# Retuned division of the pair units among the reduction engines, and the gather-time arithmetic

A Trainium2 kernel in raw Bass, reviewed for correctness before it was run.

## The reference

~~~python
import numpy as np
import jax
import jax.numpy as jnp
def _softmax(x, axis=-1):
    return jax.nn.softmax(x, axis=axis)
def _gelu(x):
    return jax.nn.gelu(x, approximate=True)
def _silu(x):
    return jax.nn.silu(x)
def _sigmoid(x):
    return jax.nn.sigmoid(x)
def _layernorm(x, axis=-1, eps=1e-05):
    m = jnp.mean(x, axis=axis, keepdims=True)
    v = jnp.var(x, axis=axis, keepdims=True)
    return (x - m) / jnp.sqrt(v + eps)
def _scatter_add(tgt, idx, src, axis=0):
    return tgt.at[idx].add(src)
def _segment_sum(src, seg, n):
    return jax.ops.segment_sum(src, seg, n)
kernel_name = 'mk_dlrm_tower_d1_rec_r8_37bd3c'
def setup_inputs(seed: int=0):
    np.random.seed(seed)
    _w = jnp.asarray
    def _rec_inputs():
        import jax
        import jax.numpy as jnp
        _tk = jax.random.key(seed)
        dense_ctx = jax.random.normal(jax.random.fold_in(_tk, 190), (512, 16), jnp.float32)
        ids = jnp.stack([jax.random.randint(jax.random.fold_in(_tk, 200 + f), (512,), 0, v, jnp.int32) for f, v in enumerate([1250, 12500, 12500, 1250, 125000, 12500, 12500, 125000, 1250, 1000, 1250, 1000, 1250, 1250, 1250, 12500, 12500, 1250, 1250, 1250, 1000, 1000, 1250, 1250, 12500, 1000, 125000, 1250, 1000, 1250, 1250, 1250, 1250, 1000, 1250, 1250, 1000, 1000, 1000, 1000])], axis=1)
        tbl_0 = 0.05 * jax.random.normal(jax.random.fold_in(_tk, 500 + 0), (1250, 64), jnp.float32)
        tbl_1 = 0.05 * jax.random.normal(jax.random.fold_in(_tk, 500 + 1), (12500, 64), jnp.float32)
        tbl_2 = 0.05 * jax.random.normal(jax.random.fold_in(_tk, 500 + 2), (12500, 64), jnp.float32)
        tbl_3 = 0.05 * jax.random.normal(jax.random.fold_in(_tk, 500 + 3), (1250, 64), jnp.float32)
        tbl_4 = 0.05 * jax.random.normal(jax.random.fold_in(_tk, 500 + 4), (125000, 64), jnp.float32)
        tbl_5 = 0.05 * jax.random.normal(jax.random.fold_in(_tk, 500 + 5), (12500, 64), jnp.float32)
        tbl_6 = 0.05 * jax.random.normal(jax.random.fold_in(_tk, 500 + 6), (12500, 64), jnp.float32)
        tbl_7 = 0.05 * jax.random.normal(jax.random.fold_in(_tk, 500 + 7), (125000, 64), jnp.float32)
        tbl_8 = 0.05 * jax.random.normal(jax.random.fold_in(_tk, 500 + 8), (1250, 64), jnp.float32)
        tbl_9 = 0.05 * jax.random.normal(jax.random.fold_in(_tk, 500 + 9), (1000, 64), jnp.float32)
        tbl_10 = 0.05 * jax.random.normal(jax.random.fold_in(_tk, 500 + 10), (1250, 64), jnp.float32)
        tbl_11 = 0.05 * jax.random.normal(jax.random.fold_in(_tk, 500 + 11), (1000, 64), jnp.float32)
        tbl_12 = 0.05 * jax.random.normal(jax.random.fold_in(_tk, 500 + 12), (1250, 64), jnp.float32)
        tbl_13 = 0.05 * jax.random.normal(jax.random.fold_in(_tk, 500 + 13), (1250, 64), jnp.float32)
        tbl_14 = 0.05 * jax.random.normal(jax.random.fold_in(_tk, 500 + 14), (1250, 64), jnp.float32)
        tbl_15 = 0.05 * jax.random.normal(jax.random.fold_in(_tk, 500 + 15), (12500, 64), jnp.float32)
        tbl_16 = 0.05 * jax.random.normal(jax.random.fold_in(_tk, 500 + 16), (12500, 64), jnp.float32)
        tbl_17 = 0.05 * jax.random.normal(jax.random.fold_in(_tk, 500 + 17), (1250, 64), jnp.float32)
        tbl_18 = 0.05 * jax.random.normal(jax.random.fold_in(_tk, 500 + 18), (1250, 64), jnp.float32)
        tbl_19 = 0.05 * jax.random.normal(jax.random.fold_in(_tk, 500 + 19), (1250, 64), jnp.float32)
        tbl_20 = 0.05 * jax.random.normal(jax.random.fold_in(_tk, 500 + 20), (1000, 64), jnp.float32)
        tbl_21 = 0.05 * jax.random.normal(jax.random.fold_in(_tk, 500 + 21), (1000, 64), jnp.float32)
        tbl_22 = 0.05 * jax.random.normal(jax.random.fold_in(_tk, 500 + 22), (1250, 64), jnp.float32)
        tbl_23 = 0.05 * jax.random.normal(jax.random.fold_in(_tk, 500 + 23), (1250, 64), jnp.float32)
        tbl_24 = 0.05 * jax.random.normal(jax.random.fold_in(_tk, 500 + 24), (12500, 64), jnp.float32)
        tbl_25 = 0.05 * jax.random.normal(jax.random.fold_in(_tk, 500 + 25), (1000, 64), jnp.float32)
        tbl_26 = 0.05 * jax.random.normal(jax.random.fold_in(_tk, 500 + 26), (125000, 64), jnp.float32)
        tbl_27 = 0.05 * jax.random.normal(jax.random.fold_in(_tk, 500 + 27), (1250, 64), jnp.float32)
        tbl_28 = 0.05 * jax.random.normal(jax.random.fold_in(_tk, 500 + 28), (1000, 64), jnp.float32)
        tbl_29 = 0.05 * jax.random.normal(jax.random.fold_in(_tk, 500 + 29), (1250, 64), jnp.float32)
        tbl_30 = 0.05 * jax.random.normal(jax.random.fold_in(_tk, 500 + 30), (1250, 64), jnp.float32)
        tbl_31 = 0.05 * jax.random.normal(jax.random.fold_in(_tk, 500 + 31), (1250, 64), jnp.float32)
        tbl_32 = 0.05 * jax.random.normal(jax.random.fold_in(_tk, 500 + 32), (1250, 64), jnp.float32)
        tbl_33 = 0.05 * jax.random.normal(jax.random.fold_in(_tk, 500 + 33), (1000, 64), jnp.float32)
        tbl_34 = 0.05 * jax.random.normal(jax.random.fold_in(_tk, 500 + 34), (1250, 64), jnp.float32)
        tbl_35 = 0.05 * jax.random.normal(jax.random.fold_in(_tk, 500 + 35), (1250, 64), jnp.float32)
        tbl_36 = 0.05 * jax.random.normal(jax.random.fold_in(_tk, 500 + 36), (1000, 64), jnp.float32)
        tbl_37 = 0.05 * jax.random.normal(jax.random.fold_in(_tk, 500 + 37), (1000, 64), jnp.float32)
        tbl_38 = 0.05 * jax.random.normal(jax.random.fold_in(_tk, 500 + 38), (1000, 64), jnp.float32)
        tbl_39 = 0.05 * jax.random.normal(jax.random.fold_in(_tk, 500 + 39), (1000, 64), jnp.float32)
        _rk = jax.random.fold_in(_tk, 7)
        W_top1 = 0.0354441 * jax.random.normal(jax.random.fold_in(_tk, 801), (796, 512), jnp.float32)
        W_top2 = 0.0441942 * jax.random.normal(jax.random.fold_in(_tk, 802), (512, 256), jnp.float32)
        W_top3 = 0.0625 * jax.random.normal(jax.random.fold_in(_tk, 803), (256, 1), jnp.float32)
        b_top1 = jnp.zeros((512,), jnp.float32)
        b_top2 = jnp.zeros((256,), jnp.float32)
        return (dense_ctx, ids, tbl_0, tbl_1, tbl_2, tbl_3, tbl_4, tbl_5, tbl_6, tbl_7, tbl_8, tbl_9, tbl_10, tbl_11, tbl_12, tbl_13, tbl_14, tbl_15, tbl_16, tbl_17, tbl_18, tbl_19, tbl_20, tbl_21, tbl_22, tbl_23, tbl_24, tbl_25, tbl_26, tbl_27, tbl_28, tbl_29, tbl_30, tbl_31, tbl_32, tbl_33, tbl_34, tbl_35, tbl_36, tbl_37, tbl_38, tbl_39, W_top1, b_top1, W_top2, b_top2, W_top3)
    dense_ctx, ids, tbl_0, tbl_1, tbl_2, tbl_3, tbl_4, tbl_5, tbl_6, tbl_7, tbl_8, tbl_9, tbl_10, tbl_11, tbl_12, tbl_13, tbl_14, tbl_15, tbl_16, tbl_17, tbl_18, tbl_19, tbl_20, tbl_21, tbl_22, tbl_23, tbl_24, tbl_25, tbl_26, tbl_27, tbl_28, tbl_29, tbl_30, tbl_31, tbl_32, tbl_33, tbl_34, tbl_35, tbl_36, tbl_37, tbl_38, tbl_39, W_top1, b_top1, W_top2, b_top2, W_top3 = _rec_inputs()
    def _L0_rec_setup():
        import jax, jax.numpy as jnp
        import numpy as np
        B, N, E = (1024, 40, 64)
        P = N * (N - 1) // 2
        def _pair_indices(n):
            row, col = ([], [])
            for i in range(n - 1):
                for j in range(i + 1, n):
                    row.append(i)
                    col.append(j)
            return (np.asarray(row), np.asarray(col))
        key = jax.random.key(seed)
        k1, k2 = jax.random.split(key)
        inputs = jax.random.normal(k1, (B, N, E), dtype=jnp.float32)
        std = float(np.sqrt(2.0 / (E + E)))
        param = jax.random.normal(k2, (E, P, E), dtype=jnp.float32) * std
        return {'inputs': inputs, 'param': param}
    _L0_rec_all = _L0_rec_setup()
    _L0_rec_in = {k: v for k, v in _L0_rec_all.items() if k in ('param',)}
    del _L0_rec_all
    return {'dense_ctx': dense_ctx, 'ids': ids, 'tbl_0': tbl_0, 'tbl_1': tbl_1, 'tbl_2': tbl_2, 'tbl_3': tbl_3, 'tbl_4': tbl_4, 'tbl_5': tbl_5, 'tbl_6': tbl_6, 'tbl_7': tbl_7, 'tbl_8': tbl_8, 'tbl_9': tbl_9, 'tbl_10': tbl_10, 'tbl_11': tbl_11, 'tbl_12': tbl_12, 'tbl_13': tbl_13, 'tbl_14': tbl_14, 'tbl_15': tbl_15, 'tbl_16': tbl_16, 'tbl_17': tbl_17, 'tbl_18': tbl_18, 'tbl_19': tbl_19, 'tbl_20': tbl_20, 'tbl_21': tbl_21, 'tbl_22': tbl_22, 'tbl_23': tbl_23, 'tbl_24': tbl_24, 'tbl_25': tbl_25, 'tbl_26': tbl_26, 'tbl_27': tbl_27, 'tbl_28': tbl_28, 'tbl_29': tbl_29, 'tbl_30': tbl_30, 'tbl_31': tbl_31, 'tbl_32': tbl_32, 'tbl_33': tbl_33, 'tbl_34': tbl_34, 'tbl_35': tbl_35, 'tbl_36': tbl_36, 'tbl_37': tbl_37, 'tbl_38': tbl_38, 'tbl_39': tbl_39, 'W_top1': W_top1, 'b_top1': b_top1, 'W_top2': W_top2, 'b_top2': b_top2, 'W_top3': W_top3, 'L0_rec_param': _L0_rec_in['param']}
def reference(dense_ctx, ids, tbl_0, tbl_1, tbl_2, tbl_3, tbl_4, tbl_5, tbl_6, tbl_7, tbl_8, tbl_9, tbl_10, tbl_11, tbl_12, tbl_13, tbl_14, tbl_15, tbl_16, tbl_17, tbl_18, tbl_19, tbl_20, tbl_21, tbl_22, tbl_23, tbl_24, tbl_25, tbl_26, tbl_27, tbl_28, tbl_29, tbl_30, tbl_31, tbl_32, tbl_33, tbl_34, tbl_35, tbl_36, tbl_37, tbl_38, tbl_39, W_top1, b_top1, W_top2, b_top2, W_top3, L0_rec_param):
    import jax
    import jax.numpy as jnp
    def _L0_rec_ref(inputs, param):
        import jax, jax.numpy as jnp
        import numpy as np
        B, N, E = (1024, 40, 64)
        P = N * (N - 1) // 2
        def _pair_indices(n):
            row, col = ([], [])
            for i in range(n - 1):
                for j in range(i + 1, n):
                    row.append(i)
                    col.append(j)
            return (np.asarray(row), np.asarray(col))
        n = inputs.shape[1]
        rowidx, colidx = _pair_indices(n)
        p = inputs[:, rowidx]
        q = inputs[:, colidx]
        out = jnp.einsum('bie,fie,bif->bi', p, param, q)
        return out[:, None, :]
    e = jnp.stack([tbl_0[ids[:, 0]], tbl_1[ids[:, 1]], tbl_2[ids[:, 2]], tbl_3[ids[:, 3]], tbl_4[ids[:, 4]], tbl_5[ids[:, 5]], tbl_6[ids[:, 6]], tbl_7[ids[:, 7]], tbl_8[ids[:, 8]], tbl_9[ids[:, 9]], tbl_10[ids[:, 10]], tbl_11[ids[:, 11]], tbl_12[ids[:, 12]], tbl_13[ids[:, 13]], tbl_14[ids[:, 14]], tbl_15[ids[:, 15]], tbl_16[ids[:, 16]], tbl_17[ids[:, 17]], tbl_18[ids[:, 18]], tbl_19[ids[:, 19]], tbl_20[ids[:, 20]], tbl_21[ids[:, 21]], tbl_22[ids[:, 22]], tbl_23[ids[:, 23]], tbl_24[ids[:, 24]], tbl_25[ids[:, 25]], tbl_26[ids[:, 26]], tbl_27[ids[:, 27]], tbl_28[ids[:, 28]], tbl_29[ids[:, 29]], tbl_30[ids[:, 30]], tbl_31[ids[:, 31]], tbl_32[ids[:, 32]], tbl_33[ids[:, 33]], tbl_34[ids[:, 34]], tbl_35[ids[:, 35]], tbl_36[ids[:, 36]], tbl_37[ids[:, 37]], tbl_38[ids[:, 38]], tbl_39[ids[:, 39]]], axis=1)
    z = _L0_rec_ref(e, L0_rec_param)
    z = z.reshape(z.shape[0], -1)
    h = jnp.concatenate([z, dense_ctx], axis=1)
    h = jnp.maximum(h @ W_top1 + b_top1, 0.0)
    h = jnp.maximum(h @ W_top2 + b_top2, 0.0)
    y = h @ W_top3
    return y
_drawn_inputs = setup_inputs
def setup_inputs(seed=0):
    import zlib
    import numpy as np
    out = dict(_drawn_inputs(seed))
    spreads = {'b_top1': (0.0, 0.1), 'b_top2': (0.0, 0.1)}
    factors = {}
    for name, (base, spread) in spreads.items():
        noise = np.random.default_rng([zlib.crc32(name.encode()), seed]).standard_normal(out[name].shape)
        drawn = base * np.exp(spread * noise) if base else spread * noise
        out[name] = jnp.asarray(drawn.astype(out[name].dtype))
    for name, factor in factors.items():
        out[name] = (out[name] * factor).astype(out[name].dtype)
    return out
~~~

## The kernel before

This version passed the check below.

~~~python
import concourse.bass as bass
from concourse import mybir
from contextlib import ExitStack
F32 = mybir.dt.float32
U32 = mybir.dt.uint32
ALU = mybir.AluOpType
ACT = mybir.ActivationFunctionType
AX_X = mybir.AxisListType.X
P = 128
BANK = 512
QUAD = 32
DENSE = 16
U_TILES = 3
W_SLOTS = 3
SLOTS = 8
T_LAG = 3
S_LAG = 4
V_LAG = 1
H_LAG = 5
GROUP_LAG = 3
PAIR_LAG = 2
TURN_BACK = 6
TURNS_BACK = [0, 0, 0, 0, 0, 0, 0, 0, 2, 2, 4, 4]
PAIRED_FROM = 12
GATHER_FIRST, GATHER_FROM, GATHER_STEP = 10, 6, 5
APART, LAYER_STEP = 3, 4
NO_SCALAR = 14
LAST_UNITS = 13
SHARES = [(0, 0.55, 0.35, 0.1, 0.0), (14, 0.42, 0.33, 0.0, 0.25)]
def cut_units(N, E, BB):
    owed = {by: 0.0 for by in "TSVH"}
    units, stretches = [], []
    total = 2 * sum((n - n % 2 + 2) // 4 * 2 - (n - n % 2) // 2 % 2 + n % 2 for n in range(N // 2))
    def add(**d):
        at = [x for x in SHARES if x[0] <= len(units)][-1][1:]
        for by, share in zip("TSVH", at):
            owed[by] += share
        if d["by"] != "C":
            owed[d["by"]] -= 1
        else:
            owed["T"] -= 1
        units.append(dict(d, q=len(stretches) - 1))
    for s in range(2):
        for n in range(N // 2):
            stretches.append({"s": s, "n": n, "first": len(units), "w": 0 if n % 2 == 0 else 3 * E})
            if n % 2:
                add(s=s, n=n, by="C")
            many = n - n % 2
            for m in range(0, many, 4):
                if many - m < 4:
                    add(s=s, n=n, by="T", m=m)
                    continue
                at = [x for x in SHARES if x[0] <= len(units)][-1][1:]
                last = n == N // 2 - 1 and (s == 1 or m + 8 > many - 4)
                if last or owed["T"] + at[0] >= 1:
                    add(s=s, n=n, by="T", m=m)
                    add(s=s, n=n, by="T", m=m + 2)
                else:
                    for c in range(2):
                        at = [x for x in SHARES if x[0] <= len(units)][-1][1:]
                        may = [by for by, share in zip("SVH", at[1:]) if share > 0 and (by != "S" or len(units) < total - NO_SCALAR and units[-1]["by"] != "S")]
                        by = max(may, key=lambda by: owed[by])
                        add(s=s, n=n, by=by, m=m, c=2 * s + c)
            stretches[-1]["end"] = len(units)
    assert len(units) == total
    for s in range(2):
        turned = [d for d in units if d["s"] == s and d["by"] in "TC"]
        groups = -(-len(turned) // (QUAD // 2))
        for x, d in enumerate(turned):
            at = groups * (QUAD // 2) - len(turned) + x
            d["g"], d["r"] = divmod(at, QUAD // 2)
        flat = {}
        for d in units:
            if d["s"] == s and d["by"] not in "TC":
                d["z"] = flat.setdefault((d["n"], d["m"]), DENSE + 16 * len(flat))
    return units, stretches
def group_counts(units, s):
    turned = 1 + max(d["g"] for d in units if d["s"] == s and d["by"] in "TC")
    flat = max([16 + d["z"] for d in units if d["s"] == s and d["by"] not in "TC"] + [0])
    return turned, flat
def cluster_pairs(n):
    a = 2 * n - 2
    return [((a, a + 1), (a + 1, a + 2)), ((a + 2, a + 3), (a + 3, a)), ((a + 2, a), (a + 3, a + 1))]
def tower_rows(N, E, BB):
    units = cut_units(N, E, BB)[0]
    rows = []
    for s in range(2):
        turned, flat = group_counts(units, s)
        at = [None] * (P * (turned + -(-flat // P)))
        for d in units:
            if d["s"] != s:
                continue
            if d["by"] in "TC":
                tiles = cluster_pairs(d["n"]) if d["by"] == "C" else [
                    tuple((2 * (d["m"] + x) + y, 2 * d["n"] + h) for y in range(2)) for h in range(2) for x in range(2)]
                for t, halves in enumerate(tiles):
                    for y, pair in enumerate(halves):
                        at[d["g"] * P + t * QUAD + 2 * d["r"] + y] = tuple(sorted(pair))
            else:
                for h in range(2):
                    for x in range(8):
                        at[turned * P + d["z"] + 8 * h + x] = (2 * d["m"] + x, 2 * d["n"] + h)
        for x in range(DENSE):
            at[turned * P + x] = x
        rows.append(at)
    return rows
def pairwise_tower_kernel(nc, dense_ctx, ids, tables, param, W_top1, b_top1, W_top2, b_top2, W_top3, out):
    B, N = ids.shape
    E = tables[0].shape[1]
    BB = B // P
    HALVES = 2
    PER = BB // HALVES
    PB = PER * P
    NC = N // 2
    H1, H2 = W_top2.shape
    M1, M2 = H1 // P, H2 // P
    ROOMS = 3
    assert 2 * E == P and BB == 4 and 2 * PB == BANK and N % 4 == 0 and dense_ctx.shape[1] == DENSE and M1 == 4 and M2 == 2
    units, stretches = cut_units(N, E, BB)
    NU, NQ = len(units), len(stretches)
    counts = [group_counts(units, s) for s in range(HALVES)]
    G = [t + -(-f // P) for t, f in counts]
    ZF = max(f for t, f in counts)
    def is_turned(u):
        return units[u]["by"] in "TC"
    def done_by(kinds, u):
        return sum(1 for x in units[:u + 1] if x["by"] in kinds)
    def rows_of(s, g):
        return P if g < counts[s][0] else min(P, counts[s][1] - (g - counts[s][0]) * P)
    def members(s, g):
        t = counts[s][0]
        return [u for u in range(NU) if units[u]["s"] == s and
                (units[u]["g"] == g if is_turned(u) else g >= t and units[u]["z"] // P == g - t)]
    def tiles_of(u):
        return range(3 if units[u]["by"] == "C" else 4)
    sum_at = {}
    waiting = [u for u in range(NU) if is_turned(u)]
    opened, closed_at = None, -GROUP_LAG
    for at in range(NU + 2 * SLOTS):
        now = []
        for u in waiting[:2]:
            group = (units[u]["s"], units[u]["g"])
            if at < u + T_LAG or group != opened and (now or at < closed_at + GROUP_LAG):
                break
            now.append(u)
            opened = group
            if u == [x for x in range(NU) if is_turned(x) and (units[x]["s"], units[x]["g"]) == group][-1]:
                closed_at = at
        if len(now) == 2 or now and (at >= now[0] + T_LAG + PAIR_LAG or closed_at == at):
            sum_at[at] = now
            waiting = waiting[len(now):]
        elif closed_at == at:
            closed_at = -GROUP_LAG
    summed_at = {u: at for at, us in sum_at.items() for u in us}
    def group_end(s, g):
        if g < counts[s][0]:
            return max(summed_at[u] for u in members(s, g))
        return max(u + {"S": S_LAG + 5, "V": V_LAG + 3, "H": H_LAG + 2}[units[u]["by"]] for u in members(s, g))
    bank_at = {}
    taken = set()
    def place(u, what, step=APART, down=False):
        apart = APART
        at = u
        while any(x in taken for x in range(at - apart + 1, at + apart)):
            at += -1 if down else 1
            if down and at < u - APART:
                at, apart = u, apart - 1
        taken.add(at)
        bank_at.setdefault(min(at, NU), []).append(what)
        return at + step
    turn_of = {}
    for q in range(1, NQ):
        s, n = stretches[q]["s"], stretches[q]["n"]
        at = stretches[q]["first"]
        if s == 1 or n >= PAIRED_FROM:
            if n % 2 == 0:
                turn_of[(s, n)] = turn_of[(s, n + 1)] = ("xx", s, n)
                place(min(at, stretches[q + 1]["first"] - 1) - TURN_BACK - (2 if s == 1 and n < 6 else 0), ("xx", s, n), down=True)
            continue
        turn_of[(s, n)] = ("x", s, n)
        at -= TURNS_BACK[n]
        bank_at.setdefault(at, []).append(("x", s, n))
        taken.add(at)
    turn_of[(0, 0)] = ("x", 0, 0)
    after = 0
    for g in sorted(range(counts[0][0], G[0]), key=lambda g: group_end(0, g)):
        after = place(max(after, group_end(0, g) + 1), ("group", 0, g))
    after = max(after, max(group_end(0, g) for g in range(G[0])) + 2)
    for m in range(M1):
        after = place(after, ("layer1", 0, m), LAYER_STEP)
    reload_after = after
    for m in range(M2):
        after = place(after, ("layer2", 0, m))
    after = place(after, ("layer3", 0, 0))
    def room(s, g):
        return g if s == 0 else (G[0] + g) % (max(G) + ROOMS)
    after = 0
    for g in sorted(range(counts[1][0], G[1]), key=lambda g: group_end(1, g)):
        after = place(max(after, group_end(1, g) + 1), ("group", 1, g))
        assert after - APART < NU
    bank_order = [("x", 0, 0)] + [e for u in range(NU + 1) for e in bank_at.get(u, [])]
    bank_count = {e: x + 1 for x, e in enumerate(bank_order)}
    emptied_at = {}
    for s in range(HALVES):
        for g in range(counts[s][0]):
            emptied_at.setdefault(group_end(s, g), []).append((s, g))
    zbank_order = [e for u in range(2 * NU) for e in emptied_at.get(u, [])]
    zbank_count = {e: x + 1 for x, e in enumerate(zbank_order)}
    for g in range(ROOMS, G[1]):
        assert g < counts[1][0] and group_end(1, g) > reload_after or g >= counts[1][0] and (
            [u for u in bank_at if ("group", 1, g) in bank_at[u]][0] >= reload_after)
    LAST = NU - LAST_UNITS
    take_at = {}
    after = LAST + 1
    for g in sorted(range(G[1]), key=lambda g: group_end(1, g) if g < counts[1][0] else max(u for u in bank_at if ("group", 1, g) in bank_at[u])):
        if g != counts[1][0] - 1:
            at = max(after, 2 + (group_end(1, g) if g < counts[1][0] else max(u for u in bank_at if ("group", 1, g) in bank_at[u])))
            take_at.setdefault(min(at, NU), []).append(g)
            after = at + 2
    first_taken = take_at[min(take_at)][0]
    def tile(u):
        return upsum[u % U_TILES if u < LAST else (LAST + 1 + (u - LAST) % 2) % U_TILES]
    def tile_before(u):
        return u - U_TILES if u < LAST else u - 2
    reduce_at = {}
    for u in range(NU):
        if units[u]["by"] in "VH":
            reduce_at.setdefault(min(u + (V_LAG if units[u]["by"] == "V" else H_LAG), NU - 1), []).append(u)
    gather_at = {}
    at = GATHER_FROM
    for s, n in [(0, n) for n in range(GATHER_FIRST, NC)] + [(1, n) for n in range(NC)]:
        for x in range(2):
            gather_at.setdefault(at + x * GATHER_STEP // 2, []).append((s, 2 * n + x))
        assert at + GATHER_STEP < [u for u in bank_at if turn_of[(s, n)] in bank_at[u]][0]
        at += GATHER_STEP
    with ExitStack() as ctx:
        def sb(name, shape, dt=F32):
            return ctx.enter_context(nc.sbuf_tensor(name, shape, dt))
        def ps(name, shape):
            return ctx.enter_context(nc.psum_tensor(name, shape, F32))
        def sem(name):
            return ctx.enter_context(nc.semaphore(name))
        WIDE = max(x["w"] + (x["n"] - x["n"] % 2) * P for x in stretches)
        rows_id = sb("rows_id", [P, BB, N], ids.dtype)
        emb = sb("emb", [P, BB, N, E])
        xT = sb("xT", [P, HALVES, NC, PB])
        w = sb("w", [P, W_SLOTS, WIDE])
        prod = sb("prod", [P, SLOTS, 2 * BANK])
        z = sb("z", [P, BB, ZF])
        zT = sb("zT", [P, max(G) + ROOMS, PB])
        w1 = sb("w1", [P, max(G), H1])
        w2 = sb("w2", [P, M1, H2])
        w3 = sb("w3", [P, M2])
        b1 = sb("b1", [P, M1])
        b2 = sb("b2", [P, M2])
        h1 = sb("h1", [P, M1, PB])
        h2 = sb("h2", [P, M2, PB])
        yT = sb("yT", [1, B])
        ident = sb("ident", [P, P])
        nil = sb("nil", [1, BANK])
        sel = sb("sel", [P, 2 * QUAD - 2])
        upsum = [ps(f"upsum{t}", [P, 2, BANK]) for t in range(U_TILES)]
        abank = ps("abank", [P, BANK])
        zbank = ps("zbank", [P, BANK])
        ids_in = sem("ids_in")
        weights_in = sem("weights_in")
        dense_in = sem("dense_in")
        w1_in = sem("w1_in")
        gathered = [[sem(f"gathered{s}_{n}") for n in range(NC)] for s in range(HALVES)]
        w_in = [sem(f"w_in{t}") for t in range(W_SLOTS)]
        ident_zero = sem("ident_zero")
        ident_ready = sem("ident_ready")
        sel_zero = sem("sel_zero")
        sel_ready = sem("sel_ready")
        u_ready = sem("u_ready")
        multiplied = sem("multiplied")
        halved = sem("halved")
        reduced_v = sem("reduced_v")
        reduced_s = sem("reduced_s")
        summed = sem("summed")
        zbank_free = sem("zbank_free")
        abank_full = sem("abank_full")
        abank_free = sem("abank_free")
        l1_done = sem("l1_done")
        h1_ready = sem("h1_ready")
        l2_done = sem("l2_done")
        h2_ready = sem("h2_ready")
        y_done = sem("y_done")
        y_ready = sem("y_ready")
        stored = sem("stored")
        WEIGHTS = 16 * 4
        def h1_home(m):
            return upsum[LAST % U_TILES][:, m // 2, m % 2 * PB:(m % 2 + 1) * PB]
        def slot(u):
            return prod[:, u % SLOTS, :]
        def z_view(u):
            d = units[u]
            return z[:, d["c"], d["z"]:d["z"] + 16]
        block = ctx.enter_context(nc.Block())
        @block.sync
        def _(sp):
            sp.dma_start(rows_id[:], ids.rearrange("(c p) f -> p c f", p=P)).then_inc(ids_in, 16)
            loads = [q for q in range(NQ) if stretches[q]["end"] > stretches[q]["first"]]
            at_param = {}
            at = 0
            for n in range(NC):
                at_param[n] = at
                at += (0 if n % 2 == 0 else 3 * E) + (n - n % 2) * P
            def load(x):
                d = stretches[loads[x]]
                cols = d["w"] + (d["n"] - d["n"] % 2) * P
                if x >= W_SLOTS:
                    sp.wait_ge(u_ready, stretches[loads[x - W_SLOTS]]["end"])
                sp.dma_start(w[:, x % W_SLOTS, 0:cols], param[:, at_param[d["n"]]:at_param[d["n"]] + cols]).then_inc(w_in[x % W_SLOTS], 16)
            for x in range(W_SLOTS):
                load(x)
            sp.dma_start(z[:, :, 0:DENSE], dense_ctx.rearrange("(c p) d -> p c d", p=P)).then_inc(dense_in, 16)
            reloaded = False
            for x in range(W_SLOTS, len(loads)):
                if x == W_SLOTS + 6:
                    sp.dma_start(b1[:], b_top1).then_inc(weights_in, 16)
                    sp.dma_start(b2[:], b_top2).then_inc(weights_in, 16)
                    sp.dma_start(w3[:], W_top3).then_inc(weights_in, 16)
                    sp.dma_start(w2[:], W_top2.rearrange("(m p) n -> p m n", p=P)).then_inc(weights_in, 16)
                    sp.dma_start(w1[:, 0:G[0], :], W_top1[0][:, 0:G[0], :]).then_inc(w1_in, 16)
                if not reloaded and stretches[loads[x - W_SLOTS]]["end"] > reload_after:
                    sp.wait_ge(abank_full, bank_count[("layer1", 0, M1 - 1)])
                    sp.dma_start(w1[:, 0:G[1], :], W_top1[1][:, 0:G[1], :]).then_inc(w1_in, 16)
                    reloaded = True
                load(x)
            assert reloaded
            sp.wait_ge(y_ready, 1)
            sp.dma_start(out.rearrange("b o -> o b"), yT[:]).then_inc(stored, 16)
            sp.wait_ge(stored, 16)
        @block.gpsimd
        def _(pool):
            pool.memset(ident[:], 0.0).then_inc(ident_zero, 1)
            pool.wait_ge(ident_zero, 1)
            pool.affine_select(out=ident[:], in_=ident[:], compare_op=ALU.not_equal, fill=1.0, base=0,
                               pattern=[[-1, P]], channel_multiplier=1).then_inc(ident_ready, 1)
            pool.wait_ge(ids_in, 16)
            def gather(s, f):
                for c in range(s * PER, (s + 1) * PER):
                    pool.indirect_dma_start(
                        emb[:, c, f, :], None, tables[f],
                        bass.IndirectOffsetOnAxis(ap=rows_id[:, c, f:f + 1].bitcast(U32), axis=0),
                    ).then_inc(gathered[s][f // 2], 16)
            for n in range(GATHER_FIRST):
                gather(0, 2 * n)
                gather(0, 2 * n + 1)
            for u in range(NU):
                for s, f in gather_at.get(u, []):
                    pool.wait_ge(multiplied, u)
                    gather(s, f)
                if units[u]["by"] == "H":
                    pool.wait_ge(multiplied, u + 1)
                    p = slot(u).rearrange("p (q h f) -> p q h f", h=2, f=E // 2)
                    pool.tensor_tensor(p[:, :, 0, :], p[:, :, 0, :], p[:, :, 1, :], ALU.add).then_inc(halved, 1)
        @block.tensor
        def _(pe):
            pe.wait_ge(ident_ready, 1)
            events = [0]
            opened = {}
            def take_abank():
                if events[0]:
                    pe.wait_ge(abank_free, events[0])
                events[0] += 1
            def turn_x(s, n, many):
                for x in range(many):
                    pe.wait_ge(gathered[s][n + x], 16 * 2 * PER)
                take_abank()
                for x in range(many):
                    for c in range(PER):
                        last = pe.transpose(abank[:, x * PB + c * P:x * PB + (c + 1) * P],
                                            emb[:, s * PER + c, 2 * (n + x):2 * (n + x) + 2, :].rearrange("p i e -> p (i e)"), ident[:])
                last.then_inc(abank_full, 1)
            def turn_group(s, g):
                us = members(s, g)
                if g == counts[s][0]:
                    pe.wait_ge(dense_in, 16)
                for kinds, done in (("VH", reduced_v), ("S", reduced_s)):
                    mine = [u for u in us if units[u]["by"] in kinds]
                    if mine:
                        pe.wait_ge(done, done_by(kinds, mine[-1]))
                take_abank()
                at = (g - counts[s][0]) * P
                for c in range(PER):
                    last = pe.transpose(abank[0:rows_of(s, g), c * P:(c + 1) * P],
                                        z[:, s * PER + c, at:at + rows_of(s, g)], ident[:])
                last.then_inc(abank_full, 1)
            def layer1(to, s, m, g, start, stop):
                return pe.matmul(to, w1[0:rows_of(s, g), g, m * P:(m + 1) * P], zT[0:rows_of(s, g), room(s, g), :], start=start, stop=stop)
            def take_group(g):
                if g == first_taken:
                    pe.wait_ge(w1_in, 32)
                    pe.wait_ge(multiplied, LAST - U_TILES + 1)
                if g < counts[1][0]:
                    pe.wait_ge(zbank_free, zbank_count[(1, g)])
                else:
                    pe.wait_ge(abank_free, bank_count[("group", 1, g)])
                for m in range(M1):
                    last = layer1(h1_home(m), 1, m, g, g == first_taken and m % 2 == 0, g == counts[1][0] - 1 and m % 2 == 1)
                    if g == counts[1][0] - 1 and m % 2 == 1:
                        last.then_inc(l1_done, 1)
            def fill_abank(what, s, m):
                if what in ("x", "xx"):
                    turn_x(s, m, len(what))
                    return
                if what == "group":
                    turn_group(s, m)
                    return
                take_abank()
                to = abank[:, 0:PB]
                if what == "layer1":
                    if m == 0:
                        pe.wait_ge(weights_in, WEIGHTS)
                        pe.wait_ge(w1_in, 16)
                        pe.wait_ge(zbank_free, max(zbank_count[(s, g)] for g in range(counts[s][0])))
                    for g in range(G[s]):
                        last = layer1(to, s, m, g, g == 0, g == G[s] - 1)
                if what == "layer2":
                    for x in range(M1):
                        last = pe.matmul(to, w2[:, x, m * P:(m + 1) * P], h1[:, x, :], start=(x == 0), stop=(x == M1 - 1))
                if what == "layer3":
                    for x in range(M2):
                        last = pe.matmul(abank[0:1, 0:PB], w3[:, x:x + 1], h2[:, x, :], start=(x == 0), stop=(x == M2 - 1))
                last.then_inc(abank_full, 1)
            def sum_unit(u):
                d = units[u]
                s, g = d["s"], d["g"]
                pe.wait_ge(multiplied, u + 1)
                mine = [x for x in members(s, g)]
                first = {t: [x for x in mine if t in tiles_of(x)][0] for t in range(4)}
                final = {t: [x for x in mine if t in tiles_of(x)][-1] for t in range(4)}
                if u == mine[0]:
                    if zbank_count[(s, g)] > 1:
                        pe.wait_ge(zbank_free, zbank_count[(s, g)] - 1)
                    else:
                        pe.wait_ge(sel_ready, 1)
                for t in tiles_of(u):
                    last = pe.matmul(zbank[t * QUAD:(t + 1) * QUAD, 0:PB], sel[:, QUAD - 2 - 2 * d["r"]:2 * QUAD - 2 - 2 * d["r"]],
                                     slot(u)[:, t * PB:(t + 1) * PB], start=(u == first[t]),
                                     stop=(u == final[t]))
                last.then_inc(summed, 1)
            def cluster(u):
                d = units[u]
                s, n = d["s"], d["n"]
                t = tile(u)
                lo, hi = slice(0, E), slice(E, 2 * E)
                ws = w[:, x_load % W_SLOTS, :]
                pe.matmul(t[0:E, 0, 0:PB], ws[hi, 0:E], xT[hi, s, n - 1, :], start=True, stop=True)
                pe.matmul(t[E:2 * E, 0, 0:PB], ws[lo, 0:E], xT[lo, s, n, :], start=True, stop=True)
                pe.matmul(t[0:E, 1, 0:PB], ws[lo, E:2 * E], xT[lo, s, n - 1, :], start=True, stop=True)
                pe.matmul(t[E:2 * E, 1, 0:PB], ws[hi, E:2 * E], xT[hi, s, n - 1, :], start=True, stop=True)
                pe.matmul(t[0:E, 0, PB:2 * PB], ws[hi, 2 * E:3 * E], xT[hi, s, n, :], start=True, stop=True)
                return pe.matmul(t[E:2 * E, 0, PB:2 * PB], ws[lo, 2 * E:3 * E], xT[lo, s, n - 1, :], start=True, stop=True)
            x_load = -1
            turn_x(0, 0, 1)
            for u in range(NU):
                d = units[u]
                for what, s, m in bank_at.get(u, []):
                    fill_abank(what, s, m)
                for g in take_at.get(u, []):
                    take_group(g)
                s, n = d["s"], d["n"]
                if u == stretches[d["q"]]["first"]:
                    x_load += 1
                    pe.wait_ge(abank_free, bank_count[turn_of[(s, n)]])
                    pe.wait_ge(w_in[x_load % W_SLOTS], 16 * (x_load // W_SLOTS + 1))
                if u >= U_TILES:
                    pe.wait_ge(multiplied, tile_before(u) + 1)
                if d["by"] == "C":
                    last = cluster(u)
                else:
                    base = stretches[d["q"]]["w"] + d["m"] * P
                    many = 2 if d["by"] == "T" else 1
                    for x in range(many):
                        for h in range(2):
                            rows = slice(h * E, (h + 1) * E)
                            if d["by"] == "T":
                                last = pe.matmul(tile(u)[:, h, x * PB:(x + 1) * PB],
                                                 w[rows, x_load % W_SLOTS, base + x * P:base + (x + 1) * P], xT[rows, s, n, :],
                                                 start=True, stop=True)
                            else:
                                at = (d["c"] - s * PER) * P
                                last = pe.matmul(tile(u)[:, h, :], xT[rows, s, n, at:at + P],
                                                 w[rows, x_load % W_SLOTS, base:base + BANK], start=True, stop=True)
                last.then_inc(u_ready, 1)
                for x in sum_at.get(u, []):
                    sum_unit(x)
            rest = [x for at in sorted(sum_at) if at >= NU for x in sum_at[at]]
            for x in rest[:-2]:
                sum_unit(x)
            for g in take_at.get(NU, []):
                take_group(g)
            for x in rest[-2:]:
                sum_unit(x)
            take_group(counts[1][0] - 1)
            last_tile = tile(NU - 1)
            for m in range(M1):
                pe.wait_ge(h1_ready, m + 1)
                for x in range(M2):
                    last = pe.matmul(last_tile[:, x, 0:PB], w2[:, m, x * P:(x + 1) * P], h1[:, m, :],
                                     start=(m == 0), stop=(m == M1 - 1))
                    if m == M1 - 1:
                        last.then_inc(l2_done, 1)
            for x in range(M2):
                pe.wait_ge(h2_ready, x + 1)
                last = pe.matmul(zbank[0:1, 0:PB], w3[:, x:x + 1], h2[:, x, :], start=(x == 0), stop=(x == M2 - 1))
            last.then_inc(y_done, 1)
        @block.vector
        def _(dve):
            dve.memset(nil[:], 0.0)
            dve.memset(sel[:], 0.0).then_inc(sel_zero, 1)
            dve.wait_ge(sel_zero, 1)
            dve.memset(sel[0:E, QUAD - 2:QUAD - 1], 1.0)
            dve.memset(sel[E:2 * E, QUAD - 1:QUAD], 1.0).then_inc(sel_ready, 1)
            def reduce(u):
                if units[u]["by"] == "H":
                    dve.wait_ge(halved, done_by("H", u))
                    v = slot(u).rearrange("p (q h f) -> p q h f", h=2, f=E // 2)[:, :, 0, :]
                else:
                    dve.wait_ge(multiplied, u + 1)
                    v = slot(u).rearrange("p (q f) -> p q f", f=E)
                dve.tensor_reduce(z_view(u), v, AX_X, ALU.add).then_inc(reduced_v, 1)
            for u in range(NU):
                d = units[u]
                s, n = d["s"], d["n"]
                if u >= SLOTS:
                    x = u - SLOTS
                    by = units[x]["by"]
                    if by in "TC":
                        dve.wait_ge(summed, done_by("TC", x))
                    elif by == "S":
                        dve.wait_ge(reduced_s, done_by("S", x))
                    else:
                        dve.wait_ge(reduced_v, done_by("VH", x))
                dve.wait_ge(u_ready, u + 1)
                t = tile(u)
                to = slot(u)
                if d["by"] == "C":
                    dve.tensor_tensor(to[:, 0:2 * PB], t[:, 0, :], xT[:, s, n - 1:n + 1, :].rearrange("p m b -> p (m b)"), ALU.mult)
                    dve.tensor_tensor(to[:, 2 * PB:3 * PB], t[:, 1, 0:PB], xT[:, s, n, :], ALU.mult).then_inc(multiplied, 1)
                else:
                    if d["by"] == "T":
                        f = xT[:, s:s + 1, d["m"]:d["m"] + 2, :].rearrange("p s m b -> p s (m b)")
                    else:
                        f = emb[:, d["c"]:d["c"] + 1, 2 * d["m"]:2 * d["m"] + 8, :].rearrange("p c j f -> p c (j f)")
                    dve.tensor_tensor(to.rearrange("p (h q) -> p h q", h=2), t[:], f.broadcast_to([P, 2, BANK]),
                                      ALU.mult).then_inc(multiplied, 1)
                for x in reduce_at.get(u, []):
                    reduce(x)
        @block.scalar
        def _(act):
            emptied = [0]
            events = [0]
            def empty_abank(what, s, m):
                events[0] += 1
                act.wait_ge(abank_full, events[0])
                if what == "x":
                    act.activation(xT[:, s, m, :], abank[:, 0:PB], ACT.Copy).then_inc(abank_free, 1)
                if what == "xx":
                    act.activation(xT[:, s, m:m + 2, :].rearrange("p m b -> p (m b)"), abank[:], ACT.Copy).then_inc(abank_free, 1)
                if what == "group":
                    act.activation(zT[0:rows_of(s, m), room(s, m), :], abank[0:rows_of(s, m), 0:PB], ACT.Copy).then_inc(abank_free, 1)
                if what == "layer1":
                    act.activation(h1[:, m, :], abank[:, 0:PB], ACT.Relu, bias=b1[:, m:m + 1]).then_inc(abank_free, 1)
                if what == "layer2":
                    act.activation(h2[:, m, :], abank[:, 0:PB], ACT.Relu, bias=b2[:, m:m + 1]).then_inc(abank_free, 1)
                if what == "layer3":
                    act.activation(yT[:, s * PB:(s + 1) * PB], abank[0:1, 0:PB], ACT.Copy).then_inc(abank_free, 1)
            def empty_zbank(s, g):
                emptied[0] += 1
                act.wait_ge(summed, done_by("TC", members(s, g)[-1]))
                act.activation(zT[:, room(s, g), :], zbank[:, 0:PB], ACT.Copy).then_inc(zbank_free, 1)
            def reduce(u):
                ring = slot(u)
                act.wait_ge(multiplied, u + 1)
                for x in range(16):
                    last = act.activation(ring[:, x * E:(x + 1) * E], ring[:, x * E:(x + 1) * E], ACT.Copy,
                                          accum_out=z_view(u)[:, x:x + 1])
                last.then_inc(reduced_s, 1)
            empty_abank("x", 0, 0)
            for u in range(NU + S_LAG):
                for what, s, m in bank_at.get(u, []):
                    empty_abank(what, s, m)
                for s, g in emptied_at.get(u, []):
                    if u < NU:
                        empty_zbank(s, g)
                if u >= S_LAG and units[u - S_LAG]["by"] == "S":
                    reduce(u - S_LAG)
            s = HALVES - 1
            empty_zbank(s, counts[s][0] - 1)
            for m in range(M1):
                act.wait_ge(l1_done, m // 2 + 1)
                act.activation(h1[:, m, :], h1_home(m), ACT.Relu, bias=b1[:, m:m + 1]).then_inc(h1_ready, 1)
            for x in range(M2):
                act.wait_ge(l2_done, x + 1)
                act.activation(h2[:, x, :], tile(NU - 1)[:, x, 0:PB], ACT.Relu, bias=b2[:, x:x + 1]).then_inc(h2_ready, 1)
            act.wait_ge(y_done, 1)
            act.activation(yT[:, s * PB:(s + 1) * PB], zbank[0:1, 0:PB], ACT.Copy).then_inc(y_ready, 1)
def kernel(**inputs):
    import numpy as np
    import concourse.bacc as bacc
    from concourse.bass_utils import run_bass_kernel_spmd
    nc = bacc.Bacc("TRN2", target_bir_lowering=False, num_devices=1)
    arrays = {}
    def give(name, a):
        a = np.ascontiguousarray(a)
        arrays[name] = a
        return nc.dram_tensor(name, a.shape, mybir.dt.from_np(a.dtype), kind="ExternalInput").ap()
    named = {n: give(n, inputs[n]) for n in ("ids", "dense_ctx", "W_top2")}
    for n in ("b_top1", "b_top2", "W_top3"):
        named[n] = give(n, np.asarray(inputs[n]).reshape(-1, P).T)
    B, N = inputs["ids"].shape
    E = inputs["tbl_0"].shape[1]
    NP = N * (N - 1) // 2
    tables = [give(f"tbl_{f}", inputs[f"tbl_{f}"]) for f in range(N)]
    def pair(i, j):
        return i * (N - 1) - i * (i - 1) // 2 + j - i - 1
    w1 = np.asarray(inputs["W_top1"])
    by_half = tower_rows(N, E, B // P)
    groups = max(len(at) for at in by_half) // P
    parts = np.zeros((2, groups * P, w1.shape[1]), w1.dtype)
    for s, at in enumerate(by_half):
        for row, x in enumerate(at):
            if x is not None:
                parts[s, row] = w1[NP + x] if isinstance(x, int) else w1[pair(*x)]
    named["W_top1"] = give("W_top1", parts.reshape(2, groups, P, -1).transpose(0, 2, 1, 3))
    by_f = np.asarray(inputs["L0_rec_param"])
    parts = []
    for n in range(N // 2):
        if n % 2:
            tile = np.zeros((2 * E, 3 * E), by_f.dtype)
            (a0, a1), (b0, b1), (c0, c1) = cluster_pairs(n)
            for (mult, other), rows, cols in ((a0, E, 0), (a1, 0, 0), (b0, E, 2 * E), (b1, 0, 2 * E), (c0, 0, E), (c1, E, E)):
                m = by_f[:, pair(min(mult, other), max(mult, other)), :]
                tile[rows:rows + E, cols:cols + E] = m if other > mult else m.T
            parts.append(tile)
        many = 2 * (n - n % 2)
        part = np.zeros((2, E, many, E), by_f.dtype)
        for h in range(2):
            for j in range(many):
                part[h, :, j, :] = by_f[:, pair(j, 2 * n + h), :]
        parts.append(part.reshape(2 * E, -1))
    param = give("param", np.concatenate(parts, axis=1))
    out = nc.dram_tensor("out", (B, 1), F32, kind="ExternalOutput").ap()
    pairwise_tower_kernel(nc, tables=tables, param=param, out=out, **named)
    r = run_bass_kernel_spmd(nc, [arrays], core_ids=[0])
    return r.results[0]["out"]
~~~

## The change

The change rebalances who sums each product unit: TensorE through the selector matmul, ScalarE through accumulating copies, VectorE directly, or GpSimd halving followed by VectorE. `SHARES` now has four stretches instead of two, so fewer units go to the turned path in the second half and more go to ScalarE and GpSimd. A small VectorE share is kept through unit 149. The gather times are computed with a true division and truncated, so that a fractional `GATHER_STEP` could be used.

~~~diff
--- before.py
+++ after.py
@@ -25,9 +25,9 @@
 GATHER_FIRST, GATHER_FROM, GATHER_STEP = 10, 6, 5
 APART, LAYER_STEP = 3, 4
 NO_SCALAR = 14
 LAST_UNITS = 13
-SHARES = [(0, 0.55, 0.35, 0.1, 0.0), (14, 0.42, 0.33, 0.0, 0.25)]
+SHARES = [(0, 0.45, 0.4, 0.15, 0.0), (12, 0.37, 0.38, 0.03, 0.22), (100, 0.22, 0.4, 0.05, 0.33), (150, 0.28, 0.37, 0.0, 0.35)]
 def cut_units(N, E, BB):
     owed = {by: 0.0 for by in "TSVH"}
     units, stretches = [], []
     total = 2 * sum((n - n % 2 + 2) // 4 * 2 - (n - n % 2) // 2 % 2 + n % 2 for n in range(N // 2))
@@ -229,9 +229,9 @@
     gather_at = {}
     at = GATHER_FROM
     for s, n in [(0, n) for n in range(GATHER_FIRST, NC)] + [(1, n) for n in range(NC)]:
         for x in range(2):
-            gather_at.setdefault(at + x * GATHER_STEP // 2, []).append((s, 2 * n + x))
+            gather_at.setdefault(int(at + x * GATHER_STEP / 2), []).append((s, 2 * n + x))
         assert at + GATHER_STEP < [u for u in bank_at if turn_of[(s, n)] in bank_at[u]][0]
         at += GATHER_STEP
     with ExitStack() as ctx:
         def sb(name, shape, dt=F32):
~~~

## The check

The check is the build for the chip, then a run in the instruction-level simulator with its race detector on. The run must end, and the outputs must be finite and agree with the reference within bounds. The ways it can end:

A. it passes
B. a data race: two accesses to the same memory (SBUF, PSUM or DRAM) that nothing orders, a PSUM bank conflict among them
C. a semaphore race: a wait that different increments can meet, or an increment or clear that is not ordered with a wait and can change what the wait sees
D. deadlock or hang: instructions wait on each other for ever, whether the build finds the cycle, the simulator stops, or the run times out
E. NaN or inf turns up in an output or on the way
F. wrong values: finite, but they differ from the reference by more than the check allows
G. a read of memory that was never written or still holds another tile's data, or an access out of bounds
H. the build refuses the kernel: no space, an operand or instruction that the hardware rules do not allow, or a check of the builder such as low-precision accumulation
I. the chip stops the program with an error

## The review, before the run

**Gather times.** `int(at + x * GATHER_STEP / 2)` with step 5 gives `at` and `at + 2`, as before. Unit counts per stretch do not depend on `SHARES`, so the x-turn positions and the gather assertion are unchanged.

**Unit cut, run by hand.**
- `cut_units` still makes 200 units, 100 per half.
- Half 0 has 40 turned units (3 groups) and 30 flat chunks (496 columns, 4 groups).
- Half 1's turned units make 2 groups, and it has 36 flat chunks (592 columns, 5 groups).
- `G` is 7 and 7, and `zT` has 10 rooms. SBUF is about 190 KiB per partition, which fits the roughly 208 KiB usable.

**Placement.**
- Half 0 flat groups land at 33, 55, 83 and 106. Layer 1 lands at 113, 122, 126 and 133, so `reload_after` is 137.
- Half 1 flat groups land at 149, 152, 169, 187 and 196, so `assert after - APART < NU` holds.
- Groups 3 to 6 reuse rooms 0 to 3 only after 137, so the `ROOMS` assertion holds.
- `take_at` is 188, 190, 192, 194, 196, 198 and group 1 is taken last. `h1_home` is tile 1, last read by unit 184, and `pe.wait_ge(multiplied, LAST - U_TILES + 1)` covers that.

**zbank.** Half 1's last turned group runs from 156 to 199. Its sum ends at 202, so it is emptied after the ACT loop as written. Each quadrant's first matmul has `start` and writes all 32 rows, so no unwritten PSUM is read.

**Deadlock.** Sums trail their unit by at most 5, within the 8 slots. ScalarE reduces at +4 and H units reduce at +5, both before the slot returns at +8. PE and ACT walk the same bank order. No cycle was found.

**`reduced_v`, the place of least trust.** The waits use `done_by("VH", x)`, which assumes reductions finish in unit order. V units reduce at `V_LAG` 1 and H units at `H_LAG` 5. Before, V had a zero share once H began, so order held. Now both are live from unit 12 to 149.

The trace gives five inversions, written H/V: 22/24, 34/37, 86/88, 126/128 and 144/146. For the first, the VH units up to 22 are 5, 8, 10, 14, 17, 19 and 22, so the wait value is 7. The seventh increment in DVE order belongs to V24 (iteration 25). H22 reduces at iteration 27 and is the eighth.

*PE reader.* `turn_group(0, 3)` waits for `reduced_v >= 7`, which V24 can satisfy. The event sits at 33, after PE waited for `multiplied >= 30`. Multiply 29 follows reduce 22 in DVE order, so `z` is safe there. No other flat group ends on an H with a V close enough behind.

*Slot reuse.* Unit 30 writes `prod` slot 6, which reduce 22 reads. `dve.wait_ge(reduced_v, done_by("VH", x))` again asks for 7 and does not include reduce 22.
- `u_ready` for unit 30 implies only `multiplied >= 28`. Multiply 27 is issued just before reduce 22, so this misses by one instruction.
- DVE runs no other reduction in iterations 28 and 29 that would carry a later wait.
- Units 42, 94, 134 and 152 have the same gap.

Only VectorE program order separates this read from the overwrite. The Trainium skill's VectorE page says its drain is not a data-visibility fence, though what it measured is read-after-write. The kernel itself puts a semaphore between two VectorE memsets (`sel_zero`), which suggests that same-engine order is not taken as enough. If the detector accepts program order for a write after a read, the run passes with correct values.

**Numerics.** Only the summation order changes, in fp32. `tower_rows` uses the same cut, so the `W_top1` rows stay aligned.

Chances: A 0.38, B 0.53, C 0.02, D 0.02, E 0.01, F 0.01, G 0.01, H 0.02, I 0.00.

Forecast: B

## The result

The version failed with a data race.

~~~text
RaceCondition: Single-core race (core 0)
WRITE(prod) without proper synchronization with prior op READ(prod) which is DVE instruction #45, but this WRITE is only synchronized with DVE instructions through #44.
Prior Instruction I-2384 : DVE TensorReduce wait:S[halved]>=4 out=[dt.float32@z_set+688:[[2304, 128], [1, 16]]] in=[dt.float32@prod_set+6144:[[8192, 128], [64, 16], [1, 32]]] op=AluOpType.add axis=AxisListType.X  update:S[reduced_v]++1
Current Instruction I-2393 : DVE TensorTensor wait:S[u_ready]>=31 out=[dt.float32@prod_set+6144:[[8192, 128], [1, 512]]] in=[dt.float32@upsum0_set:[[1024, 128], [1, 512]], dt.float32@xT_set+2560:[[10240, 128], [1, 512]]] op=AluOpType.mult 
~~~

## The repair

A later version passed the same check. Against the failing version:

~~~diff
--- before.py
+++ after.py
@@ -226,6 +226,8 @@
     for u in range(NU):
         if units[u]["by"] in "VH":
             reduce_at.setdefault(min(u + (V_LAG if units[u]["by"] == "V" else H_LAG), NU - 1), []).append(u)
+    vector_order = [u for at in sorted(reduce_at) for u in reduce_at[at]]
+    vector_count = {u: x + 1 for x, u in enumerate(vector_order)}
     gather_at = {}
     at = GATHER_FROM
     for s, n in [(0, n) for n in range(GATHER_FIRST, NC)] + [(1, n) for n in range(NC)]:
@@ -378,10 +380,12 @@
                 us = members(s, g)
                 if g == counts[s][0]:
                     pe.wait_ge(dense_in, 16)
-                for kinds, done in (("VH", reduced_v), ("S", reduced_s)):
-                    mine = [u for u in us if units[u]["by"] in kinds]
-                    if mine:
-                        pe.wait_ge(done, done_by(kinds, mine[-1]))
+                mine = [u for u in us if units[u]["by"] in "VH"]
+                if mine:
+                    pe.wait_ge(reduced_v, max(vector_count[u] for u in mine))
+                mine = [u for u in us if units[u]["by"] == "S"]
+                if mine:
+                    pe.wait_ge(reduced_s, done_by("S", mine[-1]))
                 take_abank()
                 at = (g - counts[s][0]) * P
                 for c in range(PER):
@@ -534,7 +538,7 @@
                     elif by == "S":
                         dve.wait_ge(reduced_s, done_by("S", x))
                     else:
-                        dve.wait_ge(reduced_v, done_by("VH", x))
+                        dve.wait_ge(reduced_v, vector_count[x])
                 dve.wait_ge(u_ready, u + 1)
                 t = tile(u)
                 to = slot(u)
~~~

## Which parts matter

Each of these was run through the same check:

- only the part of the repair at lines 229 to 229 (from `gather_at = {}`) of the failing version: failed with a data race, as before
- the repair without its part at lines 381 to 384 (from `for kinds, done in (("VH", reduced_v), ("S", reduced_s)):`) of the failing version: passed the check
- the repair without its part at lines 537 to 537 (from `dve.wait_ge(reduced_v, done_by("VH", x))`) of the failing version: failed with a data race, as before

## Why

**The fault.** `reduced_v` is raised by VectorE in the order in which it issues its reductions. The waits on it count reductions in unit order.

`done_by("VH", x)` counts the V and H units up to `x`, while `reduce_at` places a V unit at `u + V_LAG` (1) and an H unit at `u + H_LAG` (5). A V unit numbered up to three above an H unit is therefore reduced before it.

The old `SHARES` kept the two orders equal. V had a share only below unit 14 and H only from unit 14, and `may` admits only kinds with a positive share. The new table gives both a share from unit 12 to 149.

**Units in the message.** The write waits for `u_ready` >= 31, so it belongs to unit 30. `prod` offset 6144 is 6 × 1024, slot 6, which unit 22 used before. Stretches n = 0 to 10 hold 0+1+1+2+2+3+3+4+4+5+5 = 30 units, so unit 30 is the cluster that opens n = 11. Its first multiply reads `xT` from 10 × 256 = 2560, as printed. The reduction waits for `halved` >= 4, which fits unit 22 as the fourth H unit (14, 17, 19, 22).

**Order on VectorE.**
1. The reductions of 5, 8, 10, 14, 17 and 19 make six.
2. Iteration 25 reduces V24, the seventh.
3. Iteration 27 issues multiply 27 and then the reduction of H22, the eighth.
4. Iteration 30 waits for `done_by("VH", 22)`, which is 7. V24 has already supplied that, so the wait says nothing of H22.

The other wait of unit 30 does not cover it either. PE computes unit 30 after `multiplied` >= `tile_before(30) + 1` = 28, which reaches multiply 27 and stops.

Counting from 1, and leaving out waits, there are 4 memsets, 33 multiply instructions (28 units, 5 of them clusters with two each) and 7 reductions before H22. That puts multiply 27 at #44 and the reduction at #45, the numbers the tool prints.

**The repair.** `vector_order` lists units as `reduce_at` issues them, and `vector_count` gives each its place. `dve.wait_ge(reduced_v, vector_count[x])` then asks for 8 at unit 30, a value that only the completion of H22's reduction supplies. Iteration 27 has already issued it, so VectorE does not wait on work behind itself. This cures the fault: the wait now names the reader of the slot.

The runs settle which lines count. Without the line at 537 the race stays. Without the part in `turn_group` the version passes. The definitions alone change nothing, as they are then unused. The smallest repair shown to pass is the two definitions plus the slot wait.

The `turn_group` change corrects the same wrong count in a PE wait. With these shares it is not needed for the check, though other shares could expose it (not run). The gather edit has no part in this: with step 5 both forms give `at` and `at + 2`, and the repair leaves it in place.

**Not settled.** The tool printed one race. The later places that the review lists (units 42, 94, 134 and 152) were not reported one by one.

## On a chip

Nothing shown demonstrates harm on a chip, and it looks unlikely here: VectorE issues in order, and the multiplies of units 28 and 29 stand between the reduction and the overwrite. The Trainium skill's "VectorE: DVE Perf Modes" says the next op does not start until the pipe empties, but also that a next op that is not held starts earlier; the same-engine staleness it measured is read-after-write, and one intervening VectorE op removed it. A write after a read at this distance is not measured there, so this is inference.

## The review in hindsight

The review was right about the race, down to the units. The deciding step was to list the V and H units in both orders and see that "the wait value is 7" while H22 "is the eighth", then to follow `u_ready` and find that it "misses by one instruction". The tool's #44 and #45 say the same.

Its judgement that the PE wait for group 3 was covered by `multiplied` agrees with the run that passed without the `turn_group` part.

Two flaws are real. It counted 36 flat chunks and 592 columns in half 1, but the tool prints a `z` row of 2304 = 4 × 576, so no half has more than 35 chunks; this does not touch the race. It also left 0.38 on a pass because the detector might accept program order, and leaned on `sel_zero` as the sign against that. Stronger evidence stood in the faulty line: `dve.wait_ge(reduced_v, done_by("VH", x))` is VectorE waiting on a semaphore that only VectorE raises. Such a wait would be pointless if same-engine order were enough.

## What to carry to other kernels

When several kinds of compute instruction on one in-order engine raise one semaphore with different lags, compute each wait value from the order of issue, not from the order of the items. A change to a tuning table can break a count that was right only because two kinds never overlapped, so list the issue order again around every place where they now mix. In this run the race detector counted a write after a read on the same engine as unordered, because no wait covered the read.
